# A change to a kernel

A Trainium2 kernel in raw Bass. Each change is traced through the code before it is run; then its result is given, and at the end why.

## The inputs

The reference program's inputs, by name, type and shape:

~~~text
L0_attn_x: float32 [8, 512, 128]
L0_attn_Wq: float32 [128, 128]
L0_attn_bq: float32 [128]
L0_attn_Wk: float32 [128, 128]
L0_attn_bk: float32 [128]
L0_attn_Wv: float32 [128, 128]
L0_attn_bv: float32 [128]
L0_attn_Wo: float32 [128, 128]
L0_attn_bo: float32 [128]
L0_ffn_W1: float32 [512, 128]
L0_ffn_b1: float32 [512]
L0_ffn_W2: float32 [128, 512]
L0_ffn_b2: float32 [128]
~~~

## The kernel

This version passes the check below. Parts that the changes do not touch are left out, as marked.

~~~python
import itertools
from contextlib import ExitStack
import numpy as np
import concourse.bass as bass
from concourse import mybir
ALU = mybir.AluOpType
ACT = mybir.ActivationFunctionType
AX_X = mybir.AxisListType.X
F32 = mybir.dt.float32
F32R = mybir.dt.float32r
F16 = mybir.dt.float16
BF16 = mybir.dt.bfloat16
P = 128
B, S, D = 8, 512, 128
H = 16
DH = D // H
F = 512
T = S // P
FT = F // P
QUAD = 4
NQ = H // QUAD
NPAIR = H // 2
PARTS = 2
PROD = PARTS * PARTS * DH
TILE_ROWS = 64
ROWS_EXP = TILE_ROWS
ROWS_MAX = ROWS_EXP - PARTS
STEPS = NPAIR * T
# ... lines 29 to 35 stand in the diff
ODD = 16
LN_EPS = 1e-5
Q_EPS = 1e-5
SCALE = float(DH) ** -0.5
STACK_LANDED = 16 * 4
ROWS_FILLED = 16 * 2
ROPE_STEPS = 5
SPLIT_STEPS = 2
FIRST_CONST_DMAS = 4
# ... lines 45 to 56 stand in the diff
    "e m out_T", "e m ffn1_stats@5 ffn1_up1", "e m", "e ffn1_up2 pv m", "e m ffn1_up3 pv max_T2", "e m", "e out m",
    "e m ffn1_down0", "e m ffn1_down1 attn_stats ffn2_stats", "e m", "e ffn1_down2 ffn1_down3 pv m", "e pv m",
    "e m max_T3 pv heads_copy0 ffn2_T", "e pv heads_T0 m", "e m ffn2_up0 pv ffn2_up1", "e m", "e v m", "e pv ffn2_up2 m",
# ... lines 60 to 70 left out
def work(b, n):
    found = []
    for word in PLANS[b][n].split():
        name, _, ahead = word.partition("@")
        name, part = (name[:-1], int(name[-1])) if name[-1].isdigit() else (name, 0)
        j = b + (int(ahead) if ahead else AHEAD.get(name.split("_")[0], 0))
# ... lines 77 to 105 stand in the diff
END_FILL_SPLIT = 8
END_FILL_HIDDEN = 6
# ... lines 108 to 111 left out
        for use in work(*divmod(n, STEPS)):
# ... lines 113 to 118 left out
PLACE = {what: place for place, what in enumerate(SCORE_ORDER)}
def wait(engine, semaphore, value):
    if value > 0:
        engine.wait_ge(semaphore, value)
def macaron_layer(nc, x, w_qk, b_qk, wv, bv, wo, bo, w1, b1, w2, b2, ident, rope_cos, rope_sin, out):
    with ExitStack() as ctx:
        def sb(name, shape, dt=F32):
            return ctx.enter_context(nc.sbuf_tensor(name, shape, dt))
        def psum(name, shape, dt=F32):
            return ctx.enter_context(nc.psum_tensor(name, shape, dt))
        def sem(name):
            return ctx.enter_context(nc.semaphore(name))
        resid = sb("resid", [P, B * T, D])
        probs = sb("probs", [P, RING, QUAD, S])
        q_stack = sb("q_stack", [P, 2, NPAIR, S], F32R)
        k_stack = sb("k_stack", [P, 2, NPAIR, S], F32R)
# ... lines 135 to 140 left out
        w_proj = sb("w_proj", [P, 6, D])
        b1_col = sb("b1_col", [P, FT])
        bqk_col = sb("bqk_col", [P, 4])
# ... lines 144 to 146 left out
        ident_f = sb("ident_f", [P, P])
        ones_f = sb("ones_f", [P, P])
        cos_t = sb("cos_t", [P, S])
        sin_t = sb("sin_t", [P, S])
# ... lines 151 to 153 left out
        normed = {n: sb(f"normed_{n}", [P, T, D]) for n in ("ffn1", "attn", "ffn2")}
        stats = {n: sb(f"stats_{n}", [P, T, 6]) for n in normed}
        mean_var = {n: sb(f"mean_var_{n}", [P, T, 2]) for n in normed}
        var_eps = {n: sb(f"var_eps_{n}", [P, T]) for n in normed}
        rstd = {n: sb(f"rstd_{n}", [P, T]) for n in normed}
        xb = {n: sb(f"xb_{n}", [P, T, D]) for n in ("ffn1", "out", "ffn2")}
# ... lines 160 to 162 left out
        x_T = sb("x_T", [P, S])
        qk = {n: sb(f"{n}_32", [P, S]) for n in "qk"}
        qk_swap = {n: sb(f"{n}_swap", [P, S]) for n in "qk"}
        qk_parts = {n: sb(f"{n}_parts", [P, PARTS, S], F32R) for n in "qk"}
        rope_a = {n: sb(f"rope_a_{n}", [P, S]) for n in "qk"}
        rope_b = {n: sb(f"rope_b_{n}", [P, S]) for n in "qk"}
# ... lines 169 to 176 stand in the diff
        attn_out = sb("attn_out", [P, T, 2, NPAIR * DH])
        attn_T = sb("attn_T", [P, S])
        unit = psum("unit", [P, UNITS, 2, S])
        heads_acc = psum("heads_acc", [P, S])
        side = psum("side", [P, S])
        scratch = {n: nc.dram_tensor(f"{n}_scratch", [2, PARTS, PARTS, P, S], F32, kind="Internal").ap() for n in "qk"}
        s_x = [sem(f"x_landed_{j}") for j in range(B)]
        s_ident = sem("ident_landed")
# ... lines 185 to 187 left out
        s_const = sem("q_k_rope_consts_landed")
        s_late = sem("v_out_consts_landed")
# ... lines 190 to 192 left out
        s_rows_fill = [sem(f"stack_rows_filled_{k}") for k in ("even", "odd")]
        s_zeros = {n: sem(f"{n}_stack_slots_set_to_zero") for n in "qk"}
        s_v_fill = sem("v_heads_filled_with_constants")
# ... lines 196 to 202 left out
        s_stats = {n: sem(f"stats_done_{n}") for n in normed}
        s_var = {n: sem(f"var_ready_{n}") for n in normed}
        s_vareps = {n: sem(f"var_eps_ready_{n}") for n in normed}
        s_rstd = {n: sem(f"rstd_ready_{n}") for n in normed}
        s_normed = {n: sem(f"normed_{n}_ready") for n in normed}
        s_xb = {n: sem(f"xb_{n}_ready") for n in xb}
        s_T = {n: sem(f"normed_T_{n}_in_psum") for n in normed}
        s_hi = {n: sem(f"x_hi_{n}_ready") for n in ("ffn1", "ffn2")}
        s_lo = {n: sem(f"x_lo_{n}_ready") for n in ("ffn1", "ffn2")}
        s_up = {n: sem(f"up_{n}_in_psum") for n in ("ffn1", "ffn2")}
        s_hid = {n: sem(f"hidden_{n}_ready") for n in ("ffn1", "ffn2")}
        s_down = {n: sem(f"down_{n}_in_psum") for n in ("ffn1", "ffn2")}
        s_x1 = sem("x1_ready")
# ... lines 216 to 218 left out
        s_qk_psum = {n: sem(f"{n}_in_psum") for n in "qk"}
        s_qk = {n: sem(f"{n}_32_ready") for n in "qk"}
        s_swap = {n: sem(f"{n}_swap_landed") for n in "qk"}
        s_rope = {n: sem(f"{n}_rope_steps") for n in "qk"}
        s_first_psum = sem("first_q_k_projections_in_psum")
        s_first_rope = {n: sem(f"{n}_first_rope_steps") for n in "qk"}
        s_first_hi = {n: sem(f"{n}_first_hi_ready") for n in "qk"}
        s_first_lo = {n: sem(f"{n}_first_lo_ready") for n in "qk"}
        s_scratch = {n: sem(f"{n}_scratch_landed") for n in "qk"}
        s_stack_first = [sem(f"first_quads_landed_{k}") for k in ("even", "odd")]
        s_stack = [sem(f"stack_landed_{k}") for k in ("even", "odd")]
        s_v_psum = sem("v_in_psum")
        s_v = sem("v_heads_filled")
# ... lines 232 to 241 stand in the diff
        s_scoresT = sem("scores_T_in_psum")
        s_exp = sem("probs_ready")
# ... lines 244 to 273 left out
        def bank_of(b):
            if b == HEADS_BANK:
                return heads_acc[:]
            return side[:] if b == 0 else unit[:, UNITS - 1 - (b - 1) // 2, (b - 1) % 2, :]
        def tokens_of(b):
            return bank_of(b).rearrange("p (t d) -> p t d", t=T)
        def unit_of(use):
            return unit[:, use % UNITS, :, :]
        def unit_free(use):
            if use < UNITS:
                return None
            what, n = SCORE_ORDER[use - UNITS]
            return (s_max if what == "max" else s_exp), n + 1
# ... lines 287 to 294 stand in the diff
                return s_qk[name], index
            if name in ("q_first", "k_first"):
                return s_first_rope[name[0]], arg + 1
            if name in ("ffn1_up", "ffn2_up"):
                return s_hid[name[:4]], index * FT + (arg + 1)
            if name in ("ffn1_T", "ffn2_T"):
                return s_lo[name[:4]], index + 1
# ... lines 302 to 308 stand in the diff
        def end_up_bank(h, f):
            return bank_of(1 + 2 * h + f // 2)[:, f % 2 * (S // 2):(f % 2 + 1) * (S // 2)]
# ... lines 311 to 313 left out
        def ln_apply(engine, n, j):
            engine.wait_ge(s_rstd[n], j + 1)
            wait(engine, s_T[n], j)
            for t in range(T):
                engine.tensor_scalar(normed[n][:, t, :], resid[:, j * T + t, :], mean_var[n][:, t, 0:1],
                                     rstd[n][:, t:t + 1], ALU.subtract, ALU.mult).then_inc(s_normed[n], 1)
        def rotate_begin(engine, n, j):
# ... lines 321 to 327 stand in the diff
            done = (j - 1) * ROPE_STEPS
            engine.wait_ge(s_swap[n], j * 32)
            engine.tensor_tensor(rope_b[n][:], qk_swap[n][:], sin_t[:], ALU.mult).then_inc(s_rope[n], 1)
            engine.wait_ge(s_rope[n], done + 2)
            engine.tensor_tensor(rope_a[n][:], rope_a[n][:], rope_b[n][:], ALU.add).then_inc(s_rope[n], 1)
        def rope_parts(engine, n, j):
# ... lines 334 to 339 stand in the diff
                                 ALU.subtract).then_inc(s_rope[n], 1)
        def part_to_scratch(engine, n, j, c):
            to = scratch[n][j % 2, c, :, :, :] if n == "q" else scratch[n][j % 2, :, c, :, :]
            part = qk_parts[n][:, c, :].bitcast(F32).unsqueeze(1).to_broadcast([P, PARTS, S])
            engine.dma_start(to.rearrange("c p t -> p c t"), part).then_inc(s_scratch[n], 16)
        def rows_to_stack(engine, n, j, e, hs, landed):
            tile = q_stack if n == "q" else k_stack
            products = scratch[n][j % 2].rearrange("q k (d e h) t -> (q k d) e (h t)", d=DH, e=2)
            engine.dma_start(tile[64 * e:64 * e + PROD, j % 2, hs, :].bitcast(F32).rearrange("p h t -> p (h t)"),
                             products[:, e, hs.start * S:hs.stop * S]).then_inc(landed, 16)
        @block.sync
        def _(sp):
# ... lines 352 to 364 left out
            for n, w in enumerate((wv, wo)):
                sp.dma_start(w_proj[:, 4 + n, :], w).then_inc(s_late, 16)
            load_x(2)
            for j in range(3, B):
# ... lines 369 to 386 stand in the diff
                    part_to_scratch(sp, n, j, c)
            def stack(j, hs, landed):
                for n in "qk":
                    sp.wait_ge(s_scratch[n], (j + 1) * 16 * PARTS)
                if j == 1:
                    sp.wait_ge(s_zeros["q"], 2)
                wait(sp, s_scoresT, (j - 1) * STEPS)
                for e in range(2):
                    for n in "kq":
                        rows_to_stack(sp, n, j, e, hs, landed)
            def max_row(quad):
                g = quad % NQ
                sp.wait_ge(s_maxT, quad)
# ... lines 400 to 424 stand in the diff
                if 0 < b < B:
                    max_row(b * NQ + 1)
# ... lines 427 to 451 left out
        def _(pe):
            def scores_of(k):
                if k >= ALL_STEPS:
                    return
# ... lines 456 to 465 stand in the diff
                for e in range(2):
                    part = slice(64 * e, 64 * e + ROWS_MAX)
                    mm = pe.matmul(to[:, e, :], q_stack[part, quad // NQ % 2, pair, t * P:(t + 1) * P],
                                   k_stack[part, quad // NQ % 2, pair, :],
                                   start=True, stop=True)
                mm.then_inc(s_scores, 1)
            def scores_T_of(n):
                quad, r = divmod(n, QSTEPS)
                pair = (quad % NQ) * 2 + r % 2
                kt = r // 2
# ... lines 476 to 482 stand in the diff
                to = unit_of(PLACE["exp", n])
                for e in range(2):
                    part = slice(64 * e, 64 * e + ROWS_EXP)
# ... lines 486 to 489 left out
            def values(burst):
                quad, kt = divmod(burst, T)
                b, g = divmod(quad, NQ)
# ... lines 493 to 499 stand in the diff
                for j in range(QUAD):
                    at = (kt * 2 + half) * QUAD + j
# ... lines 502 to 505 left out
            def side_work(use):
# ... lines 507 to 511 left out
                if held[b] is not None and not (name.endswith("_down") and arg):
                    pe.wait_ge(*bank_taken(*held[b]))
# ... lines 514 to 524 stand in the diff
                elif name == "heads_T":
                    pe.wait_ge(s_heads, index * 2 + arg + 1)
# ... lines 527 to 529 left out
                elif name == "out_T":
                    pe.wait_ge(s_attn, (index + 1) * 2)
                    for t in range(T):
# ... lines 533 to 548 stand in the diff
                    for t in range(T):
                        mm = pe.matmul(to[:, t * P:(t + 1) * P], lhs[:, t * P:(t + 1) * P], w_proj[:, w, :],
# ... lines 551 to 557 left out
                elif name.endswith("_down"):
                    if arg == 0:
                        pe.wait_ge(s_hid[which], (index + 1) * FT)
                    for n in range(FT):
                        mm = pe.matmul(to[:, arg * P:(arg + 1) * P], hidden[:, n, arg * P:(arg + 1) * P],
# ... lines 563 to 568 stand in the diff
                    pe.matmul(heads_acc[:, 0:2 * P], some[:, 0:P], some, start=True, stop=True)
            pe.wait_ge(s_ones, 1)
# ... lines 571 to 575 left out
            for use in PROLOGUE:
                if use[:3] == ("ffn1_up", 0, 0):
                    pe.wait_ge(s_wq, 1)
                if use[:3] == ("ffn1_down", 0, 0):
# ... lines 580 to 606 stand in the diff
                for use in work(*divmod(n, STEPS)):
                    if use[0] == "e":
                        scores_T_of(n)
                    elif use[0] == "m":
                        scores_of(next(maxima))
# ... lines 612 to 620 stand in the diff
                values(last_burst)
            pe.wait_ge(*bank_taken(*held[0]))
# ... lines 623 to 665 left out
        def _(act):
            def side_part(use):
                if use is None:
                    return
# ... lines 670 to 679 stand in the diff
                elif name == "attn_T":
                    act.wait_ge(s_T["attn"], index + 1)
                    act.activation(x_T[:], of, ACT.Copy).then_inc(s_xT, 1)
                elif name in ("ffn1_T", "ffn2_T"):
                    act.wait_ge(s_T[which], index + 1)
                    act.activation(x_hi[:], of, ACT.Copy).then_inc(s_hi[which], 1)
                elif name in ("q", "k"):
                    act.wait_ge(s_qk_psum[name], index)
                    wait(act, s_rope[name], (index - 1) * ROPE_STEPS)
                    n = "qk".index(name)
                    act.activation(qk[name][:], of, ACT.Identity, bias=bqk_col[:, n:n + 1]).then_inc(s_qk[name], 1)
                elif name.endswith("_up"):
                    act.wait_ge(s_up[which], index * FT + (arg + 1))
                    act.activation(hidden[:, arg, :], of, ACT.Relu, bias=b1_col[:, arg:arg + 1]).then_inc(s_hid[which], 1)
                elif name == "out_T":
                    act.wait_ge(s_outT_psum, index + 1)
                    act.activation(attn_T[:], of, ACT.Copy).then_inc(s_outT, 1)
            def exps(n):
# ... lines 698 to 701 left out
                act.activation(probs[:, burst % RING, 2 * pp:2 * pp + 2, :], unit_of(PLACE["exp", n]), ACT.Exp,
                               scale=SCALE).then_inc(s_exp, 1)
            def take_heads(half):
# ... lines 705 to 714 stand in the diff
            act.activation(hidden[:, 0, :], w1_raw[:], ACT.Abs, accum_out=abs_sum[:, 0:1]).then_inc(s_abs, 1)
            act.wait_ge(s_w2, 16)
            act.activation(hidden[:, 1, :], w2_raw[:].rearrange("p n d -> p (n d)"), ACT.Abs,
# ... lines 718 to 756 stand in the diff
            act.wait_ge(s_headsT, B * 2 - 1)
            for h, cols in enumerate(end_columns):
                act.activation(heads[:, cols], heads_acc[:, cols], ACT.Copy).then_inc(s_end_heads, 1)
# ... lines 760 to 774 left out
        def _(dve):
            def ln_stats(n, j):
                if n == "ffn1":
                    dve.wait_ge(s_x[j], 16)
                else:
                    dve.wait_ge(s_x1 if n == "attn" else s_x2, j + 1)
                for t in range(T):
                    dve.bn_stats(stats[n][:, t, :], resid[:, j * T + t, :]).then_inc(s_stats[n], 1)
                dve.wait_ge(s_stats[n], (j + 1) * T)
                wait(dve, s_normed[n], j * T)
                for t in range(T):
                    dve.bn_aggr(mean_var[n][:, t, :], stats[n][:, t, :]).then_inc(s_var[n], 1)
# ... lines 787 to 796 stand in the diff
                whole = maxima[:, quad % 2, :, :]
                dve.tensor_scalar(max_parts[:, :, 0, :], whole, 1.0, 0.0, ALU.mult, ALU.add).then_inc(s_split, 1)
# ... lines 799 to 815 left out
            def side_part(use):
# ... lines 817 to 841 left out
                elif name.endswith("_down") and arg == T - 1:
                    dve.wait_ge(s_down[which], index + 1)
                    dve.wait_ge(s_xb[which], index + 1)
                    dve.tensor_tensor(batch_rows(index), tokens_of(b), xb[which][:], ALU.add)\
                       .then_inc(s_x1 if which == "ffn1" else s_y, 1)
# ... lines 847 to 852 stand in the diff
            dve.tensor_scalar(thr[:, 0, :], side[:, 0:2], 1.0 / (F * D), Q_EPS, ALU.mult, ALU.add).then_inc(s_thr, 1)
# ... lines 854 to 870 left out
            dve.tensor_scalar(b2_half[:], rows[:, 2:3, :], 0.5, None, ALU.mult).then_inc(s_b2h, 1)
            ln_apply(dve, "ffn1", 1)
# ... lines 873 to 914 stand in the diff
                    else:
                        side_part(use)
# ... lines 917 to 959 left out
        def _(pool):
# ... lines 961 to 977 left out
            pool.wait_ge(s_v_fill, 1)
            pool.memset(v_heads[:].rearrange("p b h w -> p (b h) w")[:, :, DH:WIN:2 * ODD], 1.0).then_inc(s_v_fill, 1)
# ... lines 980 to 990 stand in the diff
            ln_rstd("ffn1", 3)
            ln_apply(pool, "ffn1", 3)
# ... lines 993 to 1069 left out
~~~

## The check

Each version is built for the chip and then run in the instruction-level simulator with its race detector on. The run must end, and the outputs must be finite and agree with the reference within bounds. A version can fail by a data race, a semaphore race, a deadlock, NaN or inf, wrong values, a read of memory that it has not written, or a refusal by the build. The simulator fills memory that was never written with NaN and refuses most reads of bytes that still belong to an earlier tile.

## Change 1, to the kernel above

~~~diff
--- before.py
+++ after.py
@@ -29,7 +29,7 @@
 QSTEPS = 2 * T
 ALL_STEPS = B * STEPS
 ALL_QUADS = B * NQ
-OPEN_MAX = 8
+OPEN_MAX = 6
 RING = 4
 UNITS = 3
 WIN = 48
@@ -45,12 +45,14 @@
 LATE_CONST_DMAS = 4
 AHEAD = {"ffn1": 4, "attn": 2, "k": 2, "q": 2, "v": 1, "out": -1, "ffn2": -1}
 FIRST = [
-    "e m fill1", "e m first_max_T1", "e m m fill2 attn_T@1", "e m m fill2 k@1", "e m m q@1", "e m m ffn1_T@3",
-    "e m pv m max_T1", "e m pv m ffn1_up0@3", "e m pv ffn1_up1@3", "e m pv ffn1_up2@3", "e m ffn1_up3@3",
-    "e m pv max_T2 ffn1_stats", "e m ffn1_down0@3 ffn1_down1@3", "e pv m ffn1_down2@3 ffn1_down3@3 ", "e m", "e pv m v",
-    "e m attn_stats ffn1_T", "e m pv", "e m heads_copy0 ffn1_up0", "e m max_T3 ffn1_stats@5", "e pv m ffn1_up1",
-    "e m heads_T0 pv", "e m ffn1_up2 ffn1_up3", "e m pv ffn1_down0", "e m ffn1_down1 ffn1_down2 ffn1_down3", "e m pv",
-    "e m max_T4", "e pv m attn_T", "e m k", "e pv m", "e m q", "e m pv",
+    "e m ffn1_down2@1 ffn1_down3@1", "e m ffn1_T@2", "e m ffn1_up0@2 attn_stats@1", "e m ffn1_up1@2 first_rows1",
+    "e m m ffn1_up2@2", "e m m ffn1_up3@2 ffn1_stats@3", "e m pv m ffn1_down0@2 ffn1_down1@2",
+    "e m pv m ffn1_down2@2 ffn1_down3@2 max_T1 attn_T@1", "e m pv m k@1", "e m pv ffn1_T@3 m", "e m q@1 m",
+    "e m pv m ffn1_up0@3", "e m max_T2 ffn1_stats ffn1_up1@3", "e pv m ffn1_up2@3", "e m ffn1_up3@3", "e pv m v",
+    "e m attn_stats ffn1_down0@3 ffn1_down1@3 ffn1_down2@3 ffn1_down3@3 ", "e m pv", "e m heads_copy0",
+    "e m max_T3 ffn1_stats@5 ffn1_T", "e pv m ffn1_up0", "e m heads_T0 pv ffn1_up1", "e m ffn1_up2 ffn1_up3",
+    "e m pv ffn1_down0", "e m ffn1_down1 ffn1_down2 ffn1_down3", "e m pv", "e m max_T4", "e pv m attn_T", "e m k",
+    "e pv m", "e m q", "e m pv",
 ]
 STEADY = [
     "e m ffn1_T", "e m", "e pv m heads_copy1@-1 ffn1_up0", "e m pv max_T1", "e m", "e heads_T1@-1 pv m", "e m pv",
@@ -77,29 +79,32 @@
         if name == "max_T":
             part, j = 0, b * NQ + part
         if 0 <= j < (ALL_QUADS if name == "max_T" else B):
-            found.append((name, part, j, HEADS_BANK if name == "first_max_T" else 0))
+            found.append((name, part, j, 0))
     return found
 def on(kind, b):
     return {"ffn1": b + 4 < B, "proj": b + 2 < B, "values": b + 1 < B, "post": b > 0}[kind]
 def first_ffn(part, j, banks):
     count = {"T": 1, "up": FT, "down": T}[part]
     return [(f"ffn1_{part}", t, j, banks[t % len(banks)]) for t in range(count)]
-PROLOGUE = (first_ffn("T", 0, [0]) + first_ffn("up", 0, [1, 2, 3, 4]) + first_ffn("down", 0, [5])
+PROLOGUE = (first_ffn("T", 0, [0]) + first_ffn("up", 0, [1, 2, 3, 4]) + first_ffn("down", 0, [5, 5, 6, 6])
             + first_ffn("T", 1, [0]) + first_ffn("up", 1, [1, 2, 3, 4])
-            + [("attn_T", 0, 0, 0), ("k_first", 0, 0, 5), ("k_first", 1, 0, 6), ("q_first", 0, 0, 1), ("q_first", 1, 0, 2),
-               ("v", 0, 0, 3)]
-            + first_ffn("down", 1, [4]) + first_ffn("T", 2, [0]) + first_ffn("up", 2, [1, 2, 3, 0]))
+            + [("attn_T", 0, 0, 0), ("k_first", 0, 0, 5), ("k_first", 1, 0, 6)])
+HALF = S // 2
+Q_HALVES = [(part, half, 1 + 2 * half + part) for half in range(2) for part in range(2)]
 SIDE_BANKS = 7
 HEADS_BANK = SIDE_BANKS
-BESIDE_MAX = dict(zip((0, 1, 2, 3), first_ffn("down", 2, [0])))
-BESIDE_MAX_TAKEN = 7
-FIRST_MAX_T = {6: 0}
+WHOLE, FIRST_HALF, SECOND_HALF = slice(0, S), slice(0, HALF), slice(HALF, S)
+SPREAD = [("k", 0, WHOLE, 5), ("q", 0, FIRST_HALF, HEADS_BANK), ("k", 1, WHOLE, 1), ("q", 0, SECOND_HALF, 0),
+          ("q", 1, WHOLE, HEADS_BANK)]
+SPREAD_SET = 2 * 2 * PARTS + 1
+SPREAD_OF_HEADS, SPREAD_OF_SIDE = 2, 4
+MAX_NEEDS = [2, 2, 4, 4, 5, 5, 5, 5]
+OPENING_DOWN = ("ffn1_down", 0, 1, 0)
+OPENING = [("v", 0, 0, 0), ("fill", 4), ("spread", 0), ("spread", 1), ("spread", 2), ("max", 0), ("spread", 3), ("max", 1),
+           ("spread", 4), ("max", 2), ("ffn1_down", 0, 1, 0), ("max", 3), ("ffn1_down", 1, 1, 0), ("max", 4),
+           ("rows_spread", 0), ("max", 5), ("rows_max", 0)]
 FILL = {("ffn1_up", 0, 0): 8, ("k_first", 0, 0): 6}
 FILL_FIRST = 20
-FILL_BEFORE_MAX = 10
-FILL_BETWEEN_MAX = 4
-FILL_BEFORE_EXP = 14
-FILL_BESIDE_EXP = 4
 END_FILL_HEADS = 4
 END_FILL_OUT = 4
 END_FILL_NORM = 24
@@ -169,8 +174,11 @@
         minus_rows = sb("minus_rows", [PARTS, S])
         maxima = sb("maxima", [P, 2, 2, QSTEPS])
         max_parts = sb("max_parts", [P, 2, PARTS, QSTEPS], F32R)
-        first_parts = sb("first_parts", [P, 2, 2, PARTS, T], F32R)
-        first_max_T = [sb(f"first_max_T_{p}", [2 * PARTS * T, P]) for p in range(2)]
+        spread = sb("spread", [P, 2, 2, PARTS, P], F32R)
+        ident_r = sb("ident_r", [P, P], F32R)
+        minus_col = sb("minus_col", [P, 1])
+        minus_parts = sb("minus_parts", [P, 2, PARTS])
+        max_cols = sb("max_cols", [P, T, P], F32R)
         max_T = sb("max_T", [2 * PARTS * QSTEPS, P])
         heads = sb("heads", [P, S])
         sums_inv = sb("sums_inv", [P, T, NPAIR])
@@ -232,10 +240,16 @@
         s_scores = sem("scores_in_psum")
         s_max = sem("maxima_done")
         s_split = sem("max_split_steps")
+        s_blank = sem("spread_and_max_cols_set_to_zero")
+        s_spread = sem("spread_patterns_set")
+        s_minus = sem("minus_col_steps")
+        s_spread_psum = sem("first_operands_spread_in_psum")
+        s_first_stack = sem("first_operands_in_stack")
         s_first_split = sem("first_max_split_steps")
-        s_first_maxT_psum = sem("first_max_T_in_psum")
-        s_first_maxT = sem("first_max_T_ready")
-        s_first_maxrow = [sem(f"first_max_rows_landed_{p}") for p in range(2)]
+        s_first_rows_psum = sem("first_max_rows_in_psum")
+        s_first_rows = sem("first_max_rows_in_stack")
+        s_first_down = sem("first_down_halves_in_psum")
+        s_first_x1 = sem("first_x1_half_ready")
         s_maxT_psum = sem("max_T_in_psum")
         s_maxT = sem("max_T_ready")
         s_maxrow = sem("max_rows_landed")
@@ -287,8 +301,6 @@
         def bank_taken(name, arg, index, _):
             if name == "max_T":
                 return s_maxT, index
-            if name == "first_max_T":
-                return s_first_maxT, arg + 1
             if name == "heads_T":
                 return s_attn, index * 2 + arg + 1
             if name in ("q", "k"):
@@ -302,7 +314,9 @@
             return {"attn_T": s_xT, "v": s_v, "out_T": s_outT, "out": s_x2,
                     "ffn1_down": s_x1, "ffn2_down": s_y}[name], index + 1
         def stacked(j, g):
-            return (s_stack_first if g == 0 else s_stack)[j % 2], (j // 2 + 1) * STACK_LANDED
+            return (s_stack_first if g == (1 if j == 0 else 0) else s_stack)[j % 2], (j // 2 + 1) * STACK_LANDED
+        def spread_to(n, pair, cols):
+            return (q_stack if n == "q" else k_stack)[:, 0, pair, cols]
         last = B - 1
         ends = [slice(h * T // 2, (h + 1) * T // 2) for h in range(2)]
         end_columns = [slice(h * S // 2, (h + 1) * S // 2) for h in range(2)]
@@ -321,7 +335,7 @@
             done = (j - 1) * ROPE_STEPS
             engine.wait_ge(s_qk[n], j)
             if j == 1:
-                engine.wait_ge(s_first_lo[n], 1)
+                engine.wait_ge(s_first_lo[n], 2 if n == "q" else 1)
             wait(engine, s_rope[n], done)
             engine.tensor_tensor(rope_a[n][:], qk[n][:], cos_t[:], ALU.mult).then_inc(s_rope[n], 1)
         def rotate_end(engine, n, j):
@@ -334,6 +348,8 @@
             done = (j - 1) * ROPE_STEPS
             engine.wait_ge(s_rope[n], done + 3)
             wait(engine, s_scratch[n], j * 16 * PARTS)
+            if j == 1:
+                engine.wait_ge(s_first_rows_psum, 2)
             engine.tensor_scalar(qk_parts[n][:, 0, :], rope_a[n][:], 1.0, 0.0, ALU.mult, ALU.add).then_inc(s_rope[n], 1)
             engine.wait_ge(s_rope[n], done + 4)
             engine.tensor_tensor(qk_parts[n][:, 1, :], rope_a[n][:], qk_parts[n][:, 0, :].bitcast(F32),
@@ -369,18 +385,21 @@
                 load_x(j)
             def minus_between(slot):
                 sp.wait_ge(s_zeros["k"], slot + 1)
+                pairs = slice(2 if slot == 0 else 0, NPAIR)
                 for e in range(2):
-                    to = k_stack[TILE_ROWS * e + ROWS_MAX:TILE_ROWS * (e + 1), slot, :, :].bitcast(F32)
-                    sp.dma_start(to, minus_rows[:].unsqueeze(1).to_broadcast([PARTS, NPAIR, S])).then_inc(s_rows_fill[slot], 16)
+                    to = k_stack[TILE_ROWS * e + ROWS_MAX:TILE_ROWS * (e + 1), slot, pairs, :].bitcast(F32)
+                    sp.dma_start(to, minus_rows[:].unsqueeze(1).to_broadcast([PARTS, pairs.stop - pairs.start, S]))\
+                      .then_inc(s_rows_fill[slot], 16)
             sp.wait_ge(s_row_values, 1)
             minus_between(0)
+            minus_between(1)
             def swap(n, j):
                 sp.wait_ge(s_qk[n], j)
                 sp.dma_start(qk_swap[n][0:P // 2, :], qk[n][P // 2:P, :]).then_inc(s_swap[n], 16)
                 sp.dma_start(qk_swap[n][P // 2:P, :], qk[n][0:P // 2, :]).then_inc(s_swap[n], 16)
             def to_scratch(n, j):
                 if j > 1:
-                    sp.wait_ge(*stacked(j - 2, 0))
+                    sp.wait_ge(*stacked(j - 2, 1 if j == 2 else 0))
                     sp.wait_ge(*stacked(j - 2, NQ - 1))
                 for c in range(PARTS):
                     sp.wait_ge(s_rope[n], (j - 1) * ROPE_STEPS + ROPE_STEPS - PARTS + c + 1)
@@ -400,25 +419,18 @@
                 for e in range(2):
                     sp.dma_start(q_stack[64 * e + ROWS_MAX:64 * e + ROWS_EXP, quad // NQ % 2, g * 2:(g + 1) * 2, :].bitcast(F32),
                                  max_T[e * PARTS * QSTEPS:(e + 1) * PARTS * QSTEPS, :]).then_inc(s_maxrow, 16)
-            for c, ready in enumerate((s_first_hi["k"], s_first_lo["k"])):
-                sp.wait_ge(ready, 1)
-                part_to_scratch(sp, "k", 0, c)
-            sp.wait_ge(s_scratch["k"], 16 * PARTS)
-            for e in range(2):
-                rows_to_stack(sp, "k", 0, e, slice(0, 2), s_stack_first[0])
-            sp.wait_ge(*stacked(0, 0))
+            for n, parts in (("k", 1), ("q", 2)):
+                for c, ready in enumerate((s_first_hi[n], s_first_lo[n])):
+                    sp.wait_ge(ready, parts)
+                    part_to_scratch(sp, n, 0, c)
+            sp.wait_ge(s_zeros["k"], 1)
             sp.wait_ge(s_zeros["q"], 1)
-            stack(0, slice(2, NPAIR), s_stack[0])
-            minus_between(1)
-            for p in range(2):
-                sp.wait_ge(s_first_maxT, p + 1)
-                for e in range(2):
-                    sp.dma_start(q_stack[64 * e + ROWS_MAX:64 * e + ROWS_EXP, 0, p, :].bitcast(F32),
-                                 first_max_T[p][e * PARTS * T:(e + 1) * PARTS * T, :]).then_inc(s_first_maxrow[p], 16)
+            stack(0, slice(2, 4), s_stack_first[0])
+            stack(0, slice(4, NPAIR), s_stack[0])
             for b in range(B + 1):
                 if b == 0:
+                    max_row(1)
                     swap("k", 1)
-                    max_row(1)
                     swap("q", 1)
                 if on("values", b):
                     to_scratch("k", b + 1)
@@ -456,10 +468,12 @@
                 quad, r = divmod(k, QSTEPS)
                 pair = (quad % NQ) * 2 + r // T
                 t = r % T
-                if r == 0:
+                if quad == 0:
+                    pe.wait_ge(s_first_stack, MAX_NEEDS[r])
+                elif r == 0:
                     pe.wait_ge(*stacked(*divmod(quad, NQ)))
-                    if quad == NQ:
-                        pe.wait_ge(s_rows_fill[1], ROWS_FILLED)
+                    if quad in (1, NQ):
+                        pe.wait_ge(s_rows_fill[quad // NQ], ROWS_FILLED)
                 if (free := unit_free(PLACE["max", k])) is not None:
                     pe.wait_ge(*free)
                 to = unit_of(PLACE["max", k])
@@ -476,7 +490,7 @@
                 if quad == 0:
                     pair, kt = divmod(r, T)
                     if kt == 0:
-                        pe.wait_ge(s_first_maxrow[pair], 32)
+                        pe.wait_ge(s_first_rows, pair + 1)
                 elif r == 0:
                     pe.wait_ge(s_maxrow, quad * 32)
                 pe.wait_ge(*unit_free(PLACE["exp", n]))
@@ -493,7 +507,7 @@
                 half, odd = divmod(g, 2)
                 pe.wait_ge(s_exp, T + burst + 1 if quad == 0 else 2 * (burst + 1))
                 if burst == 0:
-                    pe.wait_ge(s_first_maxT, 2)
+                    pe.wait_ge(s_first_rows, 2)
                 if kt == 0 and not odd:
                     pe.wait_ge(s_v, b + 1)
                     wait(pe, s_heads, quad // 2)
@@ -514,11 +528,7 @@
                 held[b] = use
                 to = bank_of(b)
                 which = name.split("_")[0]
-                if name == "first_max_T":
-                    pe.wait_ge(s_first_split, (arg + 1) * SPLIT_STEPS)
-                    pe.transpose(to[0:2 * PARTS * T, 0:P], first_parts[:, arg, :, :, :].bitcast(F32).rearrange("p e c t -> p (e c t)"),
-                                 ident_f[:]).then_inc(s_first_maxT_psum, 1)
-                elif name == "max_T":
+                if name == "max_T":
                     pe.wait_ge(s_split, index * SPLIT_STEPS)
                     pe.transpose(to[0:2 * PARTS * QSTEPS, 0:P], max_parts[:].bitcast(F32).rearrange("p e c n -> p (e c n)"),
                                  ident_f[:]).then_inc(s_maxT_psum, 1)
@@ -533,16 +543,19 @@
                         mm = pe.transpose(to[:, t * P:(t + 1) * P], attn_out[:, t, :, :].rearrange("p g d -> p (g d)"), ident_f[:])
                     mm.then_inc(s_outT_psum, 1)
                 elif name in ("ffn1_T", "attn_T", "ffn2_T"):
-                    pe.wait_ge(s_normed[which], (index + 1) * T)
+                    if index > 0:
+                        pe.wait_ge(s_normed[which], (index + 1) * T)
                     for t in range(T):
+                        if index == 0:
+                            pe.wait_ge(s_normed[which], t + 1)
                         mm = pe.transpose(to[:, t * P:(t + 1) * P], normed[which][:, t, :], ident_f[:])
                     mm.then_inc(s_T[which], 1)
                 elif name in ("q", "k"):
                     pe.wait_ge(s_xT, index + 1)
                     pe.matmul(to, w_proj[:, "qk".index(name), :], x_T[:], start=True, stop=True).then_inc(s_qk_psum[name], 1)
-                elif name in ("q_first", "k_first"):
+                elif name == "k_first":
                     pe.wait_ge(s_xT, 1)
-                    pe.matmul(to, w_proj[:, 2 * arg + "qk".index(name[0]), :], x_T[:], start=True, stop=True).then_inc(s_first_psum, 1)
+                    pe.matmul(to, w_proj[:, 2 * arg + 1, :], x_T[:], start=True, stop=True).then_inc(s_first_psum, 1)
                 elif name in ("v", "out"):
                     lhs, w = (x_T, 4) if name == "v" else (attn_T, 5)
                     pe.wait_ge(s_xT if name == "v" else s_outT, index + 1)
@@ -563,6 +576,8 @@
                                        w2_q[:, n, :], start=(n == 0), stop=(n == FT - 1))
                     if arg == T - 1:
                         mm.then_inc(s_down[which], 1)
+                    elif which == "ffn1" and index == 0 and arg == T // 2 - 1:
+                        mm.then_inc(s_first_down, 1)
             def fill(count):
                 some = ones_f[:].bitcast(BF16)
                 for _ in range(count):
@@ -580,27 +595,61 @@
                     pe.wait_ge(s_wq, 2)
                 if use[:3] == ("k_first", 0, 0):
                     pe.wait_ge(s_const, 16 * FIRST_CONST_DMAS)
-                if use[0] == "v":
-                    pe.wait_ge(s_late, 16 * LATE_CONST_DMAS)
                 fill(FILL.get(use[:3], 0))
                 side_work(use)
-            fill(FILL_BEFORE_MAX)
-            pe.wait_ge(s_rows_fill[0], ROWS_FILLED)
-            for k in range(OPEN_MAX):
-                if k in FIRST_MAX_T:
-                    side_work(("first_max_T", FIRST_MAX_T[k], 0, HEADS_BANK))
-                if k < UNITS:
-                    for b in (SIDE_BANKS - 2 - 2 * k, SIDE_BANKS - 1 - 2 * k):
-                        pe.wait_ge(*bank_taken(*held[b]))
-                scores_of(k)
-                if k in BESIDE_MAX:
-                    side_work(BESIDE_MAX[k])
-                elif k < min(FIRST_MAX_T):
-                    fill(FILL_BETWEEN_MAX)
+            for part, half, b in Q_HALVES:
+                pe.wait_ge(*bank_taken(*held[b]))
+                cols = slice(half * HALF, (half + 1) * HALF)
+                pe.matmul(bank_of(b)[:, cols], w_proj[:, 2 * part, :], x_T[:, cols], start=True, stop=True).then_inc(s_first_psum, 1)
+            def spread_over(n, pair, cols, to, last):
+                for c in range(PARTS):
+                    mm = pe.matmul(to, spread[:, pair, "qk".index(n), c, :], qk_parts[n][:, c, cols], start=(c == 0),
+                                   stop=(last and c == PARTS - 1))
+                return mm
+            def rows_spread(pair):
+                if pair == 0:
+                    pe.wait_ge(s_first_stack, len(SPREAD))
+                else:
+                    pe.wait_ge(s_first_rows, pair)
+                spread_over("q", pair, WHOLE, heads_acc[:], False)
+            def rows_max(pair):
+                pe.wait_ge(s_first_split, (pair + 1) * SPLIT_STEPS)
+                for t in range(T):
+                    mm = pe.matmul(heads_acc[:, t * P:(t + 1) * P], max_cols[:, t, :], ident_r[:], start=False, stop=(t == T - 1))
+                mm.then_inc(s_first_rows_psum, 1)
+            pe.wait_ge(s_late, 16 * LATE_CONST_DMAS)
+            pe.wait_ge(s_spread, SPREAD_SET)
+            for use in OPENING:
+                if use[0] == "fill":
+                    fill(use[1])
+                elif use[0] == "spread":
+                    n, pair, cols, b = SPREAD[use[1]]
+                    pe.wait_ge(s_first_lo[n], 2 if n == "q" and cols.stop == S else 1)
+                    if b == 0:
+                        pe.wait_ge(*bank_taken(*held[0]))
+                        held[0] = None
+                    elif b == 5:
+                        pe.wait_ge(s_first_rope["k"], 2)
+                    elif b == 1:
+                        pe.wait_ge(s_first_rope["q"], 2)
+                    elif use[1] == len(SPREAD) - 1:
+                        pe.wait_ge(s_first_stack, SPREAD_OF_HEADS)
+                    spread_over(n, pair, cols, bank_of(b)[:, cols], True).then_inc(s_spread_psum, 1)
+                elif use[0] == "max":
+                    if use[1] == 0:
+                        pe.wait_ge(s_first_rope["k"], 2)
+                    if use[1] == 1:
+                        pe.wait_ge(s_first_rope["q"], 5)
+                    scores_of(use[1])
+                elif use[0] == "rows_spread":
+                    rows_spread(use[1])
+                elif use[0] == "rows_max":
+                    rows_max(use[1])
+                else:
+                    if use == OPENING_DOWN:
+                        pe.wait_ge(s_first_stack, SPREAD_OF_SIDE)
+                    side_work(use)
             held[1:SIDE_BANKS] = [None] * (SIDE_BANKS - 1)
-            pe.wait_ge(s_first_maxT, 1)
-            fill(FILL_BEFORE_EXP)
-            pe.wait_ge(s_v_fill, 2)
             burst = 0
             maxima = itertools.count(OPEN_MAX)
             for n in range(ALL_STEPS):
@@ -612,9 +661,9 @@
                     elif use[0] == "pv":
                         values(burst)
                         burst += 1
-                    elif use[0] == "fill":
-                        pe.wait_ge(s_first_maxT, use[1])
-                        fill(FILL_BESIDE_EXP)
+                    elif use[0] == "first_rows":
+                        rows_spread(use[1])
+                        rows_max(use[1])
                     else:
                         side_work(use)
             for last_burst in range(burst, ALL_STEPS // 2):
@@ -670,10 +719,7 @@
                 name, arg, index, b = use
                 of = bank_of(b)
                 which = name.split("_")[0]
-                if name == "first_max_T":
-                    act.wait_ge(s_first_maxT_psum, arg + 1)
-                    act.activation(first_max_T[arg][:], of[0:2 * PARTS * T, 0:P], ACT.Copy).then_inc(s_first_maxT, 1)
-                elif name == "max_T":
+                if name == "max_T":
                     act.wait_ge(s_maxT_psum, index)
                     wait(act, s_maxrow, (index - 1) * 32)
                     act.activation(max_T[:], of[0:2 * PARTS * QSTEPS, 0:P], ACT.Copy).then_inc(s_maxT, 1)
@@ -705,10 +751,25 @@
                 act.wait_ge(s_pv, (half + 1) * 2 * T)
                 wait(act, s_headsT, half)
                 act.activation(heads[:], heads_acc[:], ACT.Copy).then_inc(s_heads, 1)
-            def zeros(n, slot):
+            def zeros(n, slot, pairs, done):
                 tile = q_stack if n == "q" else k_stack
-                act.activation(tile[:, slot, :, :].rearrange("p h t -> p (h t)"), ones_f[:, 0:1].to_broadcast([P, NPAIR * S]),
-                               ACT.Copy, scale=0.0).then_inc(s_zeros[n], 1)
+                cols = (pairs.stop - pairs.start) * S
+                fill = act.activation(tile[:, slot, pairs, :].rearrange("p h t -> p (h t)"), ones_f[:, 0:1].to_broadcast([P, cols]),
+                                      ACT.Copy, scale=0.0)
+                if done:
+                    fill.then_inc(s_zeros[n], 1)
+            def first_hi(n, cols):
+                act.activation(qk_parts[n][:, 0, cols], rope_a[n][:, cols], ACT.Copy).then_inc(s_first_hi[n], 1)
+            def take_spread(place):
+                n, pair, cols, b = SPREAD[place]
+                act.wait_ge(s_spread_psum, place + 1)
+                if n == "k":
+                    act.activation(spread_to(n, pair, cols), bank_of(b)[:, cols], ACT.Identity, bias=minus_col[:]).then_inc(s_first_stack, 1)
+                else:
+                    act.activation(spread_to(n, pair, cols), bank_of(b)[:, cols], ACT.Copy).then_inc(s_first_stack, 1)
+            def take_rows(pair):
+                act.wait_ge(s_first_rows_psum, pair + 1)
+                act.activation(spread_to("q", pair, WHOLE), heads_acc[:], ACT.Copy).then_inc(s_first_rows, 1)
             act.dma_start(w1_raw[:], w1).then_inc(s_w1, 16)
             act.dma_start(w2_raw[:], w2.rearrange("(n p) d -> p n d", p=P)).then_inc(s_w2, 16)
             act.wait_ge(s_w1, 16)
@@ -718,39 +779,38 @@
                            accum_out=abs_sum[:, 1:2]).then_inc(s_abs, 1)
             act.wait_ge(s_b1, 16)
             act.wait_ge(s_ones, 1)
-            zeros("k", 0)
+            zeros("k", 0, slice(2, NPAIR), True)
             for use in PROLOGUE:
-                name, part, j, _ = use
                 if use[:3] == ("ffn1_T", 0, 1):
-                    zeros("q", 0)
-                if name in ("q_first", "k_first"):
-                    if part == 1:
-                        act.wait_ge(s_first_rope[name[0]], 3)
-                        act.activation(qk_parts[name[0]][:, 0, :], rope_a[name[0]][:], ACT.Copy).then_inc(s_first_hi[name[0]], 1)
-                elif name == "v":
-                    for c, ready in enumerate((s_first_hi["q"], s_first_lo["q"])):
-                        act.wait_ge(ready, 1)
-                        part_to_scratch(act, "q", 0, c)
-                elif name == "ffn1_T" and j == 2:
+                    zeros("q", 0, slice(2, NPAIR), True)
+                    zeros("k", 1, slice(0, 4), False)
+                if use[:3] == ("ffn1_up", 0, 1):
+                    zeros("k", 1, slice(4, NPAIR), True)
+                if use[0] != "k_first":
                     side_part(use)
-                    act.wait_ge(s_scratch["q"], 16 * PARTS)
-                    act.wait_ge(s_zeros["q"], 1)
-                    for e in range(2):
-                        rows_to_stack(act, "q", 0, e, slice(0, 2), s_stack_first[0])
-                else:
-                    side_part(use)
-            act.wait_ge(s_const, 16 * FIRST_CONST_DMAS)
-            zeros("k", 1)
-            zeros("q", 1)
-            side_part(("first_max_T", 0, 0, HEADS_BANK))
+            zeros("q", 1, slice(0, 4), False)
+            act.wait_ge(s_first_rope["k"], 3)
+            first_hi("k", WHOLE)
+            act.wait_ge(s_first_rope["q"], 3)
+            first_hi("q", FIRST_HALF)
+            act.wait_ge(s_minus, 3)
+            take_spread(0)
+            take_spread(1)
+            act.wait_ge(s_first_rope["q"], 6)
+            first_hi("q", SECOND_HALF)
+            take_spread(2)
+            take_spread(3)
+            take_spread(4)
+            zeros("q", 1, slice(4, NPAIR), True)
+            take_rows(0)
             for n in range(ALL_STEPS):
                 for use in work(*divmod(n, STEPS)):
                     if use[0] == "e":
                         exps(n)
                     elif use[0] == "heads_copy":
                         take_heads(use[2] * 2 + use[1])
-                    elif use[0] == "fill":
-                        continue
+                    elif use[0] == "first_rows":
+                        take_rows(use[1])
                     else:
                         side_part(use)
             act.wait_ge(s_pv, B * NQ * T)
@@ -787,10 +847,11 @@
             def split_first_max(p):
                 dve.wait_ge(s_max, (p + 1) * T)
                 whole = maxima[:, 0, :, p * T:(p + 1) * T]
-                dve.tensor_scalar(first_parts[:, p, :, 0, :], whole, 1.0, 0.0, ALU.mult, ALU.add).then_inc(s_first_split, 1)
+                hi, lo = (max_cols[:].rearrange("p t (e r) -> p e t r", e=2)[:, :, :, ROWS_MAX + c] for c in range(PARTS))
+                wait(dve, s_first_rows_psum, p)
+                dve.tensor_scalar(hi, whole, 1.0, 0.0, ALU.mult, ALU.add).then_inc(s_first_split, 1)
                 dve.wait_ge(s_first_split, p * SPLIT_STEPS + 1)
-                dve.tensor_tensor(first_parts[:, p, :, 1, :], whole, first_parts[:, p, :, 0, :].bitcast(F32),
-                                  ALU.subtract).then_inc(s_first_split, 1)
+                dve.tensor_tensor(lo, whole, hi.bitcast(F32), ALU.subtract).then_inc(s_first_split, 1)
             def split_max(quad):
                 dve.wait_ge(s_max, (quad + 1) * QSTEPS)
                 wait(dve, s_maxT_psum, quad - 1)
@@ -847,6 +908,8 @@
             dve.memset(ones_f[:], 1.0).then_inc(s_ones, 1)
             dve.memset(minus_rows[:], -1.0).then_inc(s_row_values, 1)
             dve.memset(minus_half[:], -0.5).then_inc(s_minus_half, 1)
+            dve.memset(spread[:].bitcast(F32), 0.0).then_inc(s_blank, 1)
+            dve.memset(max_cols[:].bitcast(F32), 0.0).then_inc(s_blank, 1)
             ln_stats("ffn1", 0)
             ln_apply(dve, "ffn1", 0)
             dve.wait_ge(s_gamma, 1)
@@ -873,42 +936,63 @@
             ln_stats("ffn1", 2)
             dve.wait_ge(s_late, 16 * LATE_CONST_DMAS)
             dve.tensor_copy(bv_rows[:], rows[:, 0:1, :].to_broadcast([P, T, D])).then_inc(s_bv, 1)
-            side_part(("ffn1_down", T - 1, 0, 5))
-            ln_stats("attn", 0)
+            dve.wait_ge(s_ident, 16)
+            dve.tensor_scalar(minus_parts[:], ident_f[:].rearrange("p (e r) -> p e r", e=2)[:, :, ROWS_MAX:], -1.0, None,
+                              ALU.mult).then_inc(s_minus, 1)
+            dve.wait_ge(s_minus, 1)
+            dve.tensor_tensor(minus_parts[:, 0, :], minus_parts[:, 0, :], minus_parts[:, 1, :], ALU.add).then_inc(s_minus, 1)
+            dve.wait_ge(s_minus, 2)
+            dve.tensor_tensor(minus_col[:], minus_parts[:, 0, 0:1], minus_parts[:, 0, 1:2], ALU.add).then_inc(s_minus, 1)
+            for h, ts in enumerate(ends):
+                dve.wait_ge(*((s_first_down, 1) if h == 0 else (s_down["ffn1"], 1)))
+                dve.wait_ge(s_xb["ffn1"], 1)
+                ready = s_first_x1 if h == 0 else s_x1
+                dve.tensor_tensor(resid[:, ts, :], tokens_of(5 + h)[:, ts, :], xb["ffn1"][:, ts, :], ALU.add).then_inc(ready, 1)
+                dve.wait_ge(ready, 1)
+                for t in range(ts.start, ts.stop):
+                    dve.bn_stats(stats["attn"][:, t, :], resid[:, t, :]).then_inc(s_stats["attn"], 1)
+            dve.wait_ge(s_stats["attn"], T)
+            for t in range(T):
+                dve.bn_aggr(mean_var["attn"][:, t, :], stats["attn"][:, t, :]).then_inc(s_var["attn"], 1)
             side_part(("ffn1_T", 0, 1, 0))
             ln_apply(dve, "attn", 0)
+            def first_rope(n, part, cols, b, use):
+                c = 2 * part + "qk".index(n)
+                dve.wait_ge(s_first_psum, use)
+                dve.scalar_tensor_tensor(out=(rope_a, rope_b)[part][n][:, cols], in0=bank_of(b)[:, cols], scalar=bqk_col[:, c:c + 1],
+                                         in1=(cos_t, sin_t)[part][:, cols], op0=ALU.add, op1=ALU.mult).then_inc(s_first_rope[n], 1)
+            def first_sum(n, cols, done):
+                dve.wait_ge(s_first_rope[n], done)
+                dve.tensor_tensor(rope_a[n][:, cols], rope_a[n][:, cols], rope_b[n][:, cols], ALU.add).then_inc(s_first_rope[n], 1)
+            def first_lo(n, cols, parts):
+                dve.wait_ge(s_first_hi[n], parts)
+                dve.tensor_tensor(qk_parts[n][:, 1, cols], rope_a[n][:, cols], qk_parts[n][:, 0, cols].bitcast(F32), ALU.subtract)\
+                   .then_inc(s_first_lo[n], 1)
             dve.wait_ge(s_const, 16 * FIRST_CONST_DMAS)
-            first_banks = {(name[0], part): bank_of(b) for name, part, _, b in PROLOGUE if name.endswith("_first")}
-            for use, n in enumerate("kq"):
-                for part, (to, by) in enumerate(((rope_a, cos_t), (rope_b, sin_t))):
-                    c = 2 * part + "qk".index(n)
-                    dve.wait_ge(s_first_psum, 2 * use + part + 1)
-                    dve.scalar_tensor_tensor(out=to[n][:], in0=first_banks[n, part], scalar=bqk_col[:, c:c + 1], in1=by[:],
-                                             op0=ALU.add, op1=ALU.mult).then_inc(s_first_rope[n], 1)
-                dve.wait_ge(s_first_rope[n], 2)
-                dve.tensor_tensor(rope_a[n][:], rope_a[n][:], rope_b[n][:], ALU.add).then_inc(s_first_rope[n], 1)
-            for n in "kq":
-                dve.wait_ge(s_first_hi[n], 1)
-                dve.tensor_tensor(qk_parts[n][:, 1, :], rope_a[n][:], qk_parts[n][:, 0, :].bitcast(F32), ALU.subtract)\
-                   .then_inc(s_first_lo[n], 1)
+            first_rope("k", 0, WHOLE, 5, 1)
+            first_rope("k", 1, WHOLE, 6, 2)
+            first_sum("k", WHOLE, 2)
+            first_rope("q", 0, FIRST_HALF, 1, 3)
+            first_rope("q", 1, FIRST_HALF, 2, 4)
+            first_sum("q", FIRST_HALF, 2)
+            first_lo("k", WHOLE, 1)
+            first_rope("q", 0, SECOND_HALF, 3, 5)
+            first_lo("q", FIRST_HALF, 1)
+            first_rope("q", 1, SECOND_HALF, 4, 6)
+            first_sum("q", SECOND_HALF, 5)
             dve.wait_ge(s_v_fill, 2)
             dve.wait_ge(s_bv, 1)
-            side_part(("v", 0, 0, 3))
-            ln_apply(dve, "ffn1", 2)
-            side_part(("ffn1_down", T - 1, 1, 4))
-            side_part(("ffn1_T", 0, 2, 0))
-            ln_stats("attn", 1)
-            ln_stats("ffn1", 3)
+            side_part(("v", 0, 0, 0))
+            first_lo("q", SECOND_HALF, 2)
+            dve.wait_ge(s_blank, 2)
             for k in range(OPEN_MAX):
                 max_of(k)
-                if k == BESIDE_MAX_TAKEN:
-                    side_part(BESIDE_MAX[max(BESIDE_MAX)])
             further = itertools.count(OPEN_MAX)
             for n in range(ALL_STEPS):
                 for use in work(*divmod(n, STEPS)):
                     if use[0] == "m":
                         max_of(next(further))
-                    elif use[0] == "fill":
+                    elif use[0] == "first_rows":
                         continue
                     elif use[0].endswith("_stats"):
                         ln_stats(use[0].split("_")[0], use[2])
@@ -980,11 +1064,24 @@
             pool.wait_ge(s_minus_half, 1)
             ln_rstd("ffn1", 0)
             ln_rstd("ffn1", 1)
+            pool.wait_ge(s_ident, 16)
+            pool.wait_ge(s_blank, 1)
+            channels = ident_f[:].rearrange("p (d e h) -> p e d h", d=DH, e=2)
+            for pair in range(2):
+                for n in "kq":
+                    for c in range(PARTS):
+                        pattern = spread[:, pair, "qk".index(n), c, :].rearrange("p (e r) -> p e r", e=2)[:, :, 0:PROD]
+                        pattern = pattern.rearrange("p e (q k d) -> p e q k d", q=PARTS, k=PARTS)
+                        to = pattern[:, :, c, :, :] if n == "q" else pattern[:, :, :, c, :]
+                        pool.tensor_scalar(to, channels[:, :, :, pair].unsqueeze(2).to_broadcast([P, 2, PARTS, DH]), 1.0, 0.0,
+                                           ALU.mult, ALU.add).then_inc(s_spread, 1)
+            pool.tensor_scalar(ident_r[:], ident_f[:], 1.0, 0.0, ALU.mult, ALU.add).then_inc(s_spread, 1)
             pool.wait_ge(s_b2h, 1)
             add_bias("ffn1", 0)
             ln_rstd("ffn1", 2)
             ln_rstd("attn", 0)
             add_bias("ffn1", 1)
+            ln_apply(pool, "ffn1", 2)
             ln_rstd("attn", 1)
             ln_apply(pool, "attn", 1)
             add_bias("ffn1", 2)
~~~

### Trace

1. Hunks, in order.
- OPEN_MAX goes from 8 to 6, and the FIRST plan is rewritten with `first_rows1`.
- PROLOGUE: `ffn1_down` 0 uses banks 5, 5, 6, 6. The q projections become four half-column matmuls in banks 1 to 4. SPREAD, MAX_NEEDS and OPENING are added.
- SBUF: `spread`, `ident_r`, `minus_col`, `minus_parts` and `max_cols` replace `first_parts` and `first_max_T`.
- Semaphores for blank, spread, minus, first_stack, first_rows and the down/x1 halves are added.
- `stacked`, the `rotate_begin` wait and the `rope_parts` wait change.
- SP: the minus rows of both slots go first; slot 0 fills from pair 2; quads 0 and 1 of batch 0 load differently.
- PE, ACT, DVE and Pool openings are rewritten. Pool takes `ln_apply("ffn1", 2)`.

2. Plan counts. FIRST has 32 entries, equal to STEPS = 8*4. Its `m` words are 4 (n=0..3), 16 (n=4..11) and 20 (n=12..31), which makes 40. With six opening maxima that is 46; the old plan had 38 + 8 = 46. The `pv` words number 15 in both. `max_T1` at n=7 follows 6+4+8 = 18 maxima and needs 16. `max_T2` at n=12 follows 27 and needs 24. `max_T3` at n=19 follows 34 and needs 32. All are met.

3. Prologue down, batch 0. Args 0, 1 go to bank 5 and args 2, 3 to bank 6. DVE reads `tokens_of(5 + h)[:, ts, :]` after `s_first_down` 1 or `s_down` 1. PE increments these at arg 1 and arg 3. While DVE reads bank 5, PE writes bank 6, so there is no bank collision. Bank 6 was not held before, so skipping the wait for a nonzero arg is harmless. `k_first` waits `s_x1` 1 for both banks, after both halves are read. The attention stats wait for `ready` and reach T = 4.

4. First q. `Q_HALVES` gives banks 1, 2 (first half, parts 0, 1) and 3, 4 (second half). Each waits for `bank_taken`, the `s_hid` of that up. `s_first_psum` counts 3, 4, 5, 6 match the DVE calls. The q rope steps count 1, 2, 3 (first half) and 4, 5, 6 (second), and ACT waits 3 and 6. DVE's `first_sum` waits 2 and 5. These agree.

5. Do spread banks collide with units? Unit 0 is banks 5, 6; unit 1 is 3, 4; unit 2 is 1, 2.
- Spread 0 in bank 5 waits k rope 2, so bank 5 is read. Max 0 rewrites unit 0 after `s_first_stack` 2, so ACT has taken it.
- Spread 2 in bank 1 waits q rope 2. Max 2 needs 4, so place 2 is taken.
- Max 1 uses banks 3, 4 after q rope 5, when both are read.
- Spread 3 in bank 0 waits `s_v` 1; the down there waits `SPREAD_OF_SIDE` 4.
- Spread 4 in `heads_acc` waits 2, so place 1 is taken. `rows_spread(0)` waits 5.
- Operands: maxima 0, 1 read q columns 0..255 (place 1). Maxima 2, 3 read the second half (place 3). Maxima 4, 5 need places 2 and 4. MAX_NEEDS `[2, 2, 4, 4, 5, 5, ..]` covers this.

6. Is there a cycle in the opening? PE runs spreads 0 and 1 on k lo 1 and q lo 1. ACT issued both hi parts before `take_spread(0)`. Spread 3 needs lo q 2, which needs hi q 2, which ACT issues after takes 0 and 1. Those need only PE spreads 0 and 1. DVE's v needs only the first OPENING entry. No cycle.

7. Spread values. `channels` is "p (d e h) -> p e d h", the same channel split as `rows_to_stack`. Part c goes to q index c over both k for q, and to k index c over both q for k, as the scratch layout does. PROD = 32 columns at 64e are set; the rest stay zero from the memset. Pool makes 8 writes plus `ident_r`, which makes SPREAD_SET = 9. Pool waits `s_blank` 1 first. So rows 32..61 of pairs 0, 1 come out as 0 and need no zero fill.

8. Minus rows. `minus_parts` takes identity columns 62, 63, 126, 127 times -1; the two adds leave -1 on exactly those partitions. ACT waits `s_minus` 3 before using the bias. In slot 0 the DMA fill covers pairs 2..7 only, so its pairs 0, 1 rely on this bias. They keep it for batch 2, since stack DMAs write only 32 rows per half.

9. Max rows. `max_cols[:, t, 62+c]` and 126+c get hi and lo. The matmul against the identity moves token n of tile t to column t*128+n. It runs with `start=False` onto bits that the c=0 spread set over the whole bank, so it adds, as the Trainium skill's PSUM page describes. Between `rows_spread(0)` and `rows_max(0)` only max 5 runs, in unit 2. No `fill` writes `heads_acc` there. Only the last quarter carries stop; that page says `last_mm` has no effect.

10. Overwriting `q_stack` pairs 0, 1. `take_rows(0)` follows `rows_max(0)`, behind maxima 0..3 on PE. The skill's TensorE page says matmuls complete in program order. `take_rows(1)` comes at n=3, after maxima 6 and 7 (n=0, n=1). Exp n=4 waits `s_first_rows` 2. `max_cols` is rewritten for p=1 after `s_first_rows_psum` 1. The call site of `split_first_max` is left out; its waits hold if it follows maxima 3 and 7. `values` burst 0 waits `s_first_rows` 2 before taking `heads_acc`.

11. `qk_parts` reuse. `rope_parts` at j=1 waits `s_first_rows_psum` 2, the last PE read, and the scratch DMAs by `s_scratch` 32. `rope_a` is guarded by lo 1 for k and lo 2 for q.

12. Stack semaphores. Batch 0: slice 2..3 gives `s_stack_first[0]` 64 and slice 4..7 gives `s_stack[0]` 64. `stacked(0, 1)` reads the first, and `to_scratch(2)` waits `stacked(0, 1)` and `stacked(0, 3)`. Batch 2 reaches 128 on each. Quad 1 waits `s_rows_fill[0]` and quad 4 `s_rows_fill[1]`. In slot 1 only the second half of each zero fill increments; ScalarE is a strict FIFO, and SP waits k 2 before its minus rows and q 2 before stack 1.

13. Removed waits. ACT no longer waits `s_const`, yet uses `bqk_col` at k@1; it waited for `s_first_rope`, which DVE raised after `s_const`. PE no longer waits `s_v_fill`; `s_v` follows DVE's wait on it. SP's `max_row(1)` now precedes `swap("k", 1)`, matching `max_T1` at n=7 and `k@1` at n=8.

14. Pool `ln_apply("ffn1", 2)` waits rstd 3 and `s_T` 2, so the two engines' increments of `s_normed` stay ordered. `ln_stats("ffn1", 3)` at n=5 waits 12, reached through Pool. `attn_stats@1` at n=2 needs `s_x1` 2, from the down finished at n=0. DVE's down 2 needs xb 3, which Pool reaches after attention 1.

15. Space: new tensors are 4096+512+4+16+2048 = 6676 bytes, less 1152 removed, so growth is about 5.4 KiB. Printed tensors come to about 172 KB of roughly 208 KiB; the rest is left out, so no total closes.

16. Legality: Pool writes only SBUF, and ACT and DVE take one PSUM input each. `spread` and `max_cols` are blanked through an F32 view and read as F32R. Whether a builder check objects is not settled by the code; `k_stack` is also filled through such a view by DMA.

17. No fault is found. The riskiest access is ACT's overwrite of `q_stack` pairs 0, 1 with the max rows, closed by `act.wait_ge(s_first_rows_psum, pair + 1)`. Remaining doubt lies in hidden sizes and the F32R blanking. The forecast is a pass.

Verdict before the run: it passes the check (chance of passing: 77 in 100).

### Result

The version passed the check.

## Why change 1 passed

A near version failed with a data race:

~~~text
PsumBankConflict: PSUM bank conflict (core 0): DVE READ(unit) and the earlier PE WRITE(unit) both use PSUM bank 0, partitions 0-31, and nothing orders them: the earlier instruction is PE instruction #57 and engine DVE is only synchronized with PE instructions through #49.
Prior Instruction I-505 :  PE Matmult out=[dt.float32@unit_set+384:[[3072, 128], [1, 128]]] in=[dt.float32@w2_q_set+384:[[512, 128], [1, 128]], dt.float32@hidden_set+1920:[[2048, 128], [1, 128]]] start_tensor_calc=False stop_tensor_calc=True tile_size=(128, 128) tile_position=(0, 0)  update:S[down_ffn1_in_psum]++1
[cut]
~~~

From that version to this one (the hunks that bear on the fault; 7 others are left out):

~~~diff
--- before.py
+++ after.py
@@ -86,22 +87,21 @@
     count = {"T": 1, "up": FT, "down": T}[part]
     return [(f"ffn1_{part}", t, j, banks[t % len(banks)]) for t in range(count)]
-PROLOGUE = (first_ffn("T", 0, [0]) + first_ffn("up", 0, [1, 2, 3, 4]) + first_ffn("down", 0, [5])
+PROLOGUE = (first_ffn("T", 0, [0]) + first_ffn("up", 0, [1, 2, 3, 4]) + first_ffn("down", 0, [5, 5, 6, 6])
             + first_ffn("T", 1, [0]) + first_ffn("up", 1, [1, 2, 3, 4])
             + [("attn_T", 0, 0, 0), ("k_first", 0, 0, 5), ("k_first", 1, 0, 6)])
 HALF = S // 2
-Q_HALVES = [(part, half, 1 + part) for half in range(2) for part in range(2)]
+Q_HALVES = [(part, half, 1 + 2 * half + part) for half in range(2) for part in range(2)]
 SIDE_BANKS = 7
 HEADS_BANK = SIDE_BANKS
 WHOLE, FIRST_HALF, SECOND_HALF = slice(0, S), slice(0, HALF), slice(HALF, S)
-SPREAD = [("k", 0, WHOLE, 3), ("q", 0, FIRST_HALF, HEADS_BANK), ("k", 1, WHOLE, 4), ("q", 0, SECOND_HALF, 0),
+SPREAD = [("k", 0, WHOLE, 5), ("q", 0, FIRST_HALF, HEADS_BANK), ("k", 1, WHOLE, 1), ("q", 0, SECOND_HALF, 0),
           ("q", 1, WHOLE, HEADS_BANK)]
 SPREAD_SET = 2 * 2 * PARTS + 1
 SPREAD_OF_HEADS, SPREAD_OF_SIDE = 2, 4
-MAX_NEEDS = [2, 3, 4, 4, 5, 5, 5, 5]
+MAX_NEEDS = [2, 2, 4, 4, 5, 5, 5, 5]
 OPENING_DOWN = ("ffn1_down", 0, 1, 0)
 OPENING = [("v", 0, 0, 0), ("fill", 4), ("spread", 0), ("spread", 1), ("spread", 2), ("max", 0), ("spread", 3), ("max", 1),
            ("spread", 4), ("max", 2), ("ffn1_down", 0, 1, 0), ("max", 3), ("ffn1_down", 1, 1, 0), ("max", 4),
-           ("rows_spread", 0), ("max", 5), ("ffn1_down", 2, 1, 0), ("rows_max", 0), ("ffn1_down", 3, 1, 0)]
-BESIDE_MAX_TAKEN = 5
+           ("rows_spread", 0), ("max", 5), ("rows_max", 0)]
 FILL = {("ffn1_up", 0, 0): 8, ("k_first", 0, 0): 6}
 FILL_FIRST = 20
@@ -947,5 +948,5 @@
                 dve.wait_ge(s_xb["ffn1"], 1)
                 ready = s_first_x1 if h == 0 else s_x1
-                dve.tensor_tensor(resid[:, ts, :], tokens_of(5)[:, ts, :], xb["ffn1"][:, ts, :], ALU.add).then_inc(ready, 1)
+                dve.tensor_tensor(resid[:, ts, :], tokens_of(5 + h)[:, ts, :], xb["ffn1"][:, ts, :], ALU.add).then_inc(ready, 1)
                 dve.wait_ge(ready, 1)
                 for t in range(ts.start, ts.stop):
~~~

The riskiest place is batch 0's early down projection, where DVE takes the first half while PE still computes the second. Here `first_ffn("down", 0, [5, 5, 6, 6])` puts args 0, 1 in bank 5 and args 2, 3 in bank 6. DVE reads `tokens_of(5 + h)[:, ts, :]`: bank 5 after `s_first_down` 1, bank 6 after `s_down["ffn1"]` 1.

The near version had `[5]` and `tokens_of(5)`. Its half 0 read waited only for `s_first_down`, raised after arg 1, while args 2 and 3 kept writing the same bank at other columns. The message fits: bank 0 of `unit` is `bank_of(5)`. The named matmul writes from column 384 (arg 3) and updates `down_ffn1_in_psum`. DVE is synchronized only through #49, against #57. The DVE instruction is cut, so its being the half 0 `tensor_tensor` is likely.

The rule is in the message and in the Trainium skill's PSUM page: two engines on one bank and quadrant must be ordered, even at disjoint columns. The kernel before the change used bank 5 alone safely, since its `side_part(("ffn1_down", T - 1, 0, 5))` read only after `s_down`. Later reuse is closed by `bank_taken`: `k_first` waits `s_x1` 1 for both banks.

On a chip. No chip run of this version is shown, and a pass in the simulator leaves that open.

The trace in hindsight. The forecast was right. Step 3 decided it: "While DVE reads bank 5, PE writes bank 6" is the exact separation the near version lacked. One number is misplaced: step 15 says printed tensors come to "about 172 KB", which is their total before the change (172,544 bytes); with the change they total 178,068 bytes, about 174 KiB. Its growth figures hold: 6676 less 1152 is 5524 bytes. The plan counts of step 2 (40 maxima, 46 with the opening, 15 `pv`) also recount correctly. Step 10 rested on the left-out call site of `split_first_max`, and steps 12 and 15 partly on left-out calls and sizes. The pass settles the two open doubts, for build and simulator: the tensors fit, and F32R tiles blanked through an F32 view are accepted.

To carry over. When a reader starts on half of a PSUM result before the other half is computed, and the writes of the other half do not wait for that read, check that the halves lie in different banks (or quadrants), not just different columns, and that each reader's wait covers the last write to its bank.
